# A change to a kernel

A Trainium2 kernel in raw Bass. Each change is traced through the code before it is run; then its result is given, and at the end why.

## The inputs

From the reference program:

~~~python
kernel_name = 'mk_decoder_preln_d2_seqx_r8_f68a12'
~~~

The reference program's inputs, by name, type and shape:

~~~text
x: float32 [32, 64, 256]
ctx_512: float32 [32, 64, 64]
L0_attn_W_Q: float32 [16, 256, 128]
L0_attn_W_K: float32 [16, 256, 128]
L0_attn_W_V: float32 [16, 256, 128]
L0_attn_W_O: float32 [16, 128, 256]
L0_attn_b_Q: float32 [16, 128]
L0_attn_b_K: float32 [16, 128]
L0_attn_b_V: float32 [16, 128]
L0_attn_b_O: float32 [256]
L0_ffn_ln1_w: float32 [256]
L0_ffn_ln2_w: float32 [256]
L0_ffn_Wq: float32 [256, 256]
L0_ffn_Wk: float32 [256, 256]
L0_ffn_Wv: float32 [256, 256]
L0_ffn_Wo: float32 [256, 256]
L0_ffn_A: float32 [256, 16]
L0_ffn_B: float32 [16, 1024]
L0_ffn_W_in_base: float32 [1024, 256]
L0_ffn_W_up_base: float32 [1024, 256]
L0_ffn_W_down: float32 [256, 1024]
L1_attn_W_mem: float32 [256, 288]
L1_attn_conv_k: float32 [4, 1, 288]
L1_attn_W_q: float32 [256, 512]
L1_attn_theta: float32 [1, 1, 32, 8, 8]
L1_attn_decay_slopes: float32 [28]
L1_attn_anchor_slopes: float32 [4]
L1_attn_score_scale: float32 [32]
L1_attn_W_re: float32 [32, 8, 48]
L1_attn_W_im: float32 [32, 8, 48]
L1_attn_norm_scale: float32 [1, 1, 32, 8]
L1_attn_W_out: float32 [768, 256]
L1_xattn_q_norm_w: float32 [256]
L1_xattn_k_norm_w: float32 [64]
L1_xattn_w_out: float32 [256, 256]
L1_ffn_gate_W_packed: int32 [2048, 128]
L1_ffn_gate_scales: float32 [2048, 8]
L1_ffn_up_W_packed: int32 [2048, 128]
L1_ffn_up_scales: float32 [2048, 8]
L1_ffn_down_W_packed: int32 [256, 1024]
L1_ffn_down_scales: float32 [256, 64]
~~~

## The kernel

This version passes the check below. Parts that the changes do not touch are left out, as marked.

~~~python
from contextlib import ExitStack
import numpy as np
import concourse.bass as bass
from concourse import mybir
STAGES = "123456"
ALU = mybir.AluOpType
ACT = mybir.ActivationFunctionType
F32 = mybir.dt.float32
F32R = mybir.dt.float32r
I32 = mybir.dt.int32
AX_X = mybir.AxisListType.X
P = 128
B, S, D = 32, 64, 256
TOK = B * S
NT = TOK // P
NC = D // P
EPS_LN = 1e-5
# ... lines 18 to 24 stand in the diff
    for name, n in sizes:
        out[name] = (at, n)
        at += n
    return out, at
def constants():
    cols, width = constant_columns()
    c = np.zeros((P, width), np.float32)
    def put(name, a):
        at, n = cols[name]
        c[:, at:at + n] = np.asarray(a, np.float32).reshape(P, n) if np.ndim(a) else a
    p = np.arange(P)
    put("ident", np.eye(P))
    put("tri", (p[:, None] <= p[None, :]) & (p[:, None] // S == p[None, :] // S))
    seen = np.arange(S)[None, :] <= (p % S)[:, None]
    put("mask_L0", np.where(seen, BIG, -1e5 * np.sqrt(128.0)))
# ... lines 40 to 45 stand in the diff
    put("rope_cos", np.concatenate([np.cos(ang), np.cos(ang)], 1))
    put("rope_sin", np.concatenate([-np.sin(ang), np.sin(ang)], 1))
    l = np.arange(512) % S
    put("age", np.where(p[:, None] < 28, -(S - 1 - l)[None, :], -l[None, :]))
    put("blk_k", p[:, None] // 8 == np.arange(16)[None, :])
    put("eps_ln", EPS_LN)
# ... lines 52 to 59 left out
def run_steps(eng, n, parts, unroll=2, head=None):
    last = max(lag for _, lag in parts)
    if head is None:
        head = unroll * (1 + -(-(last + 2) // unroll))
    turns = (n - head) // unroll
    if turns < 2:
        head, turns = n + last, 0
    def step(s):
        for part, lag in parts:
# ... lines 69 to 81 left out
def wait(eng, sem, value):
    if isinstance(value, int) and value <= 0:
        return
    eng.wait_ge(sem, value)
# ... lines 86 to 89 left out
        self.nc, self.ins, self.ctx = nc, ins, ctx
        self.cols, width = constant_columns()
# ... lines 92 to 95 left out
    def c(self, name, rows=P):
        at, n = self.cols[name]
        return self.const[0:rows, at:at + n]
class Room:
# ... lines 100 to 103 left out
    def sb(self, name, shape, dt=F32):
        return self.ctx.enter_context(self.nc.sbuf_tensor(f"{self.tag}_{name}", shape, dt))
    def ps(self, name, shape):
        return self.ctx.enter_context(self.nc.psum_tensor(f"{self.tag}_{name}", shape, F32))
    def sems(self, *names):
        made = [Room.kept.enter_context(self.nc.semaphore(f"{self.tag}_{n}")) for n in names]
        Room.used += made
        return made
def run_stage(core, stage):
    nc = core.nc
    with ExitStack() as ctx:
        Room.kept, Room.used = ctx, []
        stage(core)
        block = ctx.enter_context(nc.Block())
        numbers = sorted(s.num for s in Room.used)
        @block.sync
        def _(sp):
            first = 0
            for n in range(1, len(numbers) + 1):
# ... lines 123 to 129 stand in the diff
        stats, ready = core.stats, core.stats_ready
        core.stats_ready = False
        std = room.sb("std", [P, NT])
        half = room.sb("half", [P, NT])
        square = room.sb("square", [P, NT])
        root = room.sb("root", [P, NT])
        inv = room.sb("inv", [P, NT])
        stats_done, mv_done, std_done, rstd_done, square_done, root_done, inv_done = room.sems(
            "stats_done", "mv_done", "std_done", "rstd_done", "square_done", "root_done", "inv_done")
        block = ctx.enter_context(nc.Block())
        if prefetch:
# ... lines 141 to 146 stand in the diff
                for t in range(NT):
                    nc.vector.bn_stats(stats[:, t, :], core.x[:, t, :]).then_inc(stats_done, 1)
                dve.wait_ge(stats_done, NT)
            for t in range(NT):
                nc.vector.bn_aggr(mv[:, t, :], stats[:, t, :]).then_inc(mv_done, 1)
            dve.wait_ge(std_done, 1)
            nc.vector.reciprocal(rstd[:, :], std[:, :]).then_inc(rstd_done, 1)
# ... lines 154 to 157 left out
            nc.vector.tensor_tensor(half[:, :], mv[:, :, 1], rstd[:, :], ALU.mult).then_inc(square_done, 1)
            dve.wait_ge(square_done, 1)
            nc.vector.tensor_tensor(square[:, :], half[:, :], rstd[:, :], ALU.mult).then_inc(square_done, 1)
            dve.wait_ge(root_done, 1)
            nc.vector.reciprocal(inv[:, :], root[:, :]).then_inc(inv_done, 1)
            dve.wait_ge(inv_done, 1)
            nc.vector.tensor_tensor(factor[:, :], inv[:, :], rstd[:, :], ALU.mult).then_inc(inv_done, 1)
        @block.scalar
        def _(act):
            act.wait_ge(mv_done, NT)
            nc.scalar.activation(std[:, :], mv[:, :, 1], ACT.Sqrt, bias=core.c("eps_ln")).then_inc(std_done, 1)
            if rms_eps is not None:
                act.wait_ge(square_done, 2)
                nc.scalar.activation(root[:, :], square[:, :], ACT.Sqrt, bias=core.c(rms_eps)).then_inc(root_done, 1)
PARTS = ((0, 0), (0, 1), (1, 0))
def split_tokens(core, parts, mv, factor, tag, column_step=1, beside=None):
    nc = core.nc
    with ExitStack() as ctx:
        room = Room(nc, ctx, tag)
        xn = room.sb("xn", [P, 4, D])
        turned = room.ps("turned", [P, 4, 512])
        xn_done, turned_done, high_done, low_done = room.sems("xn_done", "turned_done", "high_done", "low_done")
        block = ctx.enter_context(nc.Block())
        def rows(t):
            return turned[:, t % 4, 0:D].rearrange("p (c q) -> p c q", c=NC)
        @block.vector
        def _(dve):
# ... lines 185 to 188 left out
            for t in range(NT):
                if t >= 4:
                    dve.wait_ge(turned_done, t - 3)
                nc.vector.tensor_scalar(xn[:, t % 4, :], core.x[:, t, :], mv[:, t, 0:1], factor[:, t:t + 1],
                                        ALU.subtract, ALU.mult).then_inc(xn_done, 1)
# ... lines 194 to 199 left out
            def _(pool):
                beside(pool)
        @block.scalar
        def _(act):
            for t in range(NT):
                act.wait_ge(turned_done, t + 1)
                nc.scalar.activation(parts[:, 0, :, t, :], rows(t), ACT.Copy).then_inc(high_done, 1)
        @block.tensor
        def _(pe):
            for t in range(NT):
                pe.wait_ge(xn_done, t + 1)
                wait(pe, low_done, t - 3)
                for c in range(NC):
                    cols = slice(c, D, 2) if column_step == 2 else slice(c * P, (c + 1) * P)
                    last = nc.tensor.transpose(turned[:, t % 4, c * P:(c + 1) * P], xn[:, t % 4, cols],
                                               core.c("ident"))
                last.then_inc(turned_done, 1)
def stage_L0_attention(core):
    nc, ins = core.nc, core.ins
    H, E = 16, 128
    G = 4
    TG = NT // G
    U = H * G
    SCALE = float(1.0 / np.sqrt(np.float32(E)))
    with ExitStack() as octx:
        oroom = Room(nc, octx, "s1")
        xnT = oroom.sb("xnT", [P, 2, NC, NT, P], F32R)
        mv = oroom.sb("mv", [P, NT, 2])
        rstd = oroom.sb("rstd", [P, NT])
# ... lines 229 to 234 left out
        (w_in0, w_in1, bias_in0, bias_in1, bo_in, o_full, w_low, wv_in, wv_low) = oroom.sems(
            "w_in0", "w_in1", "bias_in0", "bias_in1", "bo_in", "o_full", "w_low", "wv_in", "wv_low")
        w_in, bias_in = (w_in0, w_in1), (bias_in0, bias_in1)
        def load(sp, h, rnd, slot):
# ... lines 239 to 261 left out
        with ExitStack() as ctx:
# ... lines 263 to 266 left out
            sc = room.sb("sc", [P, TG, S])
            ex = room.sb("ex", [P, TG, S])
            mx = room.sb("mx", [P, TG])
            sm = room.sb("sm", [P, TG])
            rs = room.sb("rs", [P, TG])
            prob = room.sb("prob", [P, TG, P])
            probT = room.sb("probT", [P, TG * P])
# ... lines 274 to 277 left out
            s_ps = room.ps("s_ps", [P, 512])
            pT_ps = room.ps("pT_ps", [P, 512])
            z_ps = room.ps("z_ps", [P, 512])
            o_ps = room.ps("o_ps", [P, 2, 512])
# ... lines 282 to 289 left out
            def _(sp):
                run_steps(sp, H, [(lambda h, rnd, slot: None if isinstance(h, int) and h < 2 else load(sp, h, rnd, slot),
                                   0)], unroll=2)
            @block.tensor
            def _(pe):
                def weights(slot, part, m, c):
                    return w_parts[:, slot, part, m, c * E:(c + 1) * E]
                def values(u, g, half):
# ... lines 298 to 307 left out
                def project(u, rnd, k):
                    g, slot = k % G, k // G
# ... lines 310 to 326 left out
                def scores(u, rnd, k):
# ... lines 328 to 336 left out
                def turn(u, rnd, k):
                    pe.wait_ge(prob_done, u + 1)
                    wait(pe, pT_out, u)
                    for t in range(TG):
                        last = nc.tensor.transpose(pT_ps[:, t * P:(t + 1) * P], prob[:, t, :], core.c("ident"))
                    last.then_inc(pT_full, 1)
                def weigh(u, rnd, k):
                    pe.wait_ge(pT_out, u + 1)
                    pe.wait_ge(v_out, u + k % G + (2 if k < G else -2))
                    wait(pe, z_low, u)
                    for t in range(TG):
                        last = nc.tensor.matmul(z_ps[:, t * P:(t + 1) * P], v[:, k % G, t, k // G, :],
                                                probT[:, t * P:(t + 1) * P], start=True, stop=True)
                    last.then_inc(z_full, 1)
# ... lines 351 to 361 left out
            def _(act):
                def split_high(u, rnd, k):
                    if k % G != 1:
                        return
                    slot = k // G
# ... lines 367 to 377 left out
                def exponent(u, rnd, k):
                    act.wait_ge(shifted, u + 1)
                    nc.scalar.activation(ex[:, :, :], sc[:, :, :], ACT.Exp, scale=SCALE).then_inc(exped, 1)
                def probT_copy(u, rnd, k):
                    act.wait_ge(pT_full, u + 1)
                    nc.scalar.activation(probT[:, :], pT_ps[:, :], ACT.Copy).then_inc(pT_out, 1)
# ... lines 384 to 388 left out
                    def part(u, rnd, k):
                        if k >= G:
                            return
                        act.wait_ge(v_full, u + k + half + 1)
                        nc.scalar.activation(v[:, k, 2 * half:2 * half + 2, :, :],
                                             v_ps[:, :].rearrange("p (t h e) -> p t h e", t=2, h=2), ACT.Copy) \
                            .then_inc(v_out, 1)
# ... lines 396 to 404 left out
            def _(pool):
                def split_low(h, rnd, slot):
                    pool.wait_ge(w_high, h + 1)
                    nc.gpsimd.tensor_tensor(w_parts[:, slot, 1, :, :], w_raw[:, slot, :, :], w_parts[:, slot, 0, :, :],
                                            ALU.subtract).then_inc(w_low, 1)
                    if slot == 0:
                        pool.wait_ge(wv_high, rnd + 1)
                        nc.gpsimd.tensor_tensor(wv_parts[:, 1, :, :, :], wv_raw[:, :, :, :], wv_parts[:, 0, :, :, :],
                                                ALU.subtract).then_inc(wv_low, 1)
                run_steps(pool, H, [(split_low, 0)])
            @block.vector
            def _(dve):
                nc.vector.memset(prob[:, :, :], 0.0).then_inc(zeroed, 1)
                dve.wait_ge(zeroed, 1)
# ... lines 419 to 421 left out
                last.then_inc(zeroed, 1)
                dve.wait_ge(zeroed, 2)
                def z_low_part(u, rnd, k):
                    dve.wait_ge(z_high, u + 1)
                    nc.vector.scalar_tensor_tensor(out=zT[:, 1, :], in0=z_ps[:, :], scalar=bias[:, k // G, 2:3],
                                                   in1=zT[:, 0, :], op0=ALU.add, op1=ALU.subtract).then_inc(z_low, 1)
                def shift(u, rnd, k):
                    dve.wait_ge(s_full, u + 1)
# ... lines 430 to 433 left out
                    nc.vector.tensor_reduce(mx[:, :], sc[:, :, :], AX_X, ALU.max).then_inc(maxed, 1)
                    dve.wait_ge(maxed, u + 1)
                    nc.vector.tensor_tensor(sc[:, :, :], sc[:, :, :], mx[:, :].unsqueeze(2).to_broadcast([P, TG, S]),
                                            ALU.subtract).then_inc(shifted, 1)
                def add_out(u, rnd, k):
                    dve.wait_ge(o_full, u + 1)
# ... lines 440 to 447 left out
                def normalise(u, rnd, k):
                    dve.wait_ge(exped, u + 1)
                    nc.vector.tensor_reduce(sm[:, :], ex[:, :, :], AX_X, ALU.add).then_inc(summed, 1)
                    dve.wait_ge(summed, u + 1)
                    nc.vector.reciprocal(rs[:, :], sm[:, :]).then_inc(inverted, 1)
                    dve.wait_ge(inverted, u + 1)
                    for b in range(2):
                        rows = slice(b * S, (b + 1) * S)
                        last = nc.vector.tensor_tensor(prob[rows, :, b * S:(b + 1) * S], ex[rows, :, :],
                                                       rs[rows, :].unsqueeze(2).to_broadcast([S, TG, S]), ALU.mult)
                    last.then_inc(prob_done, 1)
                run_steps(dve, U, [(shift, 3), (normalise, 3), (z_low_part, 4), (add_out, 5)], unroll=8)
                core.stats_ready = True
# ... lines 461 to 640 stand in the diff
    H, E, R = 16, 16, 16
    PAIRS = H // 2
    KV = H if own else 4
    with ExitStack() as ctx:
        room = Room(nc, ctx, tag)
        zt = room.sb("zt", [P, 2, NC, P])
# ... lines 647 to 649 left out
        vrow = room.sb("vrow", [P, 2, 2, KV * E])
        qT = room.sb("qT", [P, 2, NC, P])
        kbd = room.sb("kbd", [P, 2, NC, 2, 2, S])
        vbd = room.sb("vbd", [P, 2, 2, PAIRS if own else KV, 2, E])
        sc = room.sb("sc", [P, H, S])
        ex = room.sb("ex", [P, 2, H, S])
        mx = room.sb("mx", [P, H])
        sm = room.sb("sm", [P, H])
        rs = room.sb("rs", [P, 2, H])
        probT = room.sb("probT", [P, 2, PAIRS // 2, P])
        att = room.sb("att", [P, 2, D])
        attT = room.sb("attT", [P, NC, P])
        th = room.sb("th", [R, P])
        s_ps = room.ps("s_ps", [P, 4, 512])
        pT_ps = room.ps("pT_ps", [P, 512])
# ... lines 665 to 667 left out
        o_ps, f_ps = of_ps[:, 0:D], of_ps[:, D:2 * D]
        def upto(n):
            return min(n, NT) if isinstance(n, int) else n
        (ready, y_done, y_added, v_in0, v_in1, qk_full, v_full, q_out, kbd_done, vbd_done, s_full, masked, maxed,
         shifted, exped, summed, inverted, pT_full, pT_out, o_full, att_done, aT_full, aT_out, f_full, tanhed,
         f_out, zeroed) = room.sems(
# ... lines 674 to 676 left out
        v_in = (v_in0, v_in1)
        block = ctx.enter_context(nc.Block())
        if not own:
            @block.sync
            def _(sp):
                def load(i, rnd, slot):
                    wait(sp, vbd_done, i - 1)
                    for half in range(2):
                        sp.dma_start(vrow[half * S:(half + 1) * S, slot, :, :],
                                     ins["ctx_512"].rearrange("b k d -> k b d")[:, bass.ds(i * 2, 2), :]) \
                            .then_inc(v_in[slot], 16)
                run_steps(sp, NT, [(load, 0)])
        @block.vector
        def _(dve):
            nc.vector.memset(vbd[:, :, :, :, :, :], 0.0).then_inc(zeroed, 1)
# ... lines 692 to 712 left out
            def spread_values(i, rnd, k):
# ... lines 714 to 717 left out
                for half in range(2):
                    rows = slice(half * S, (half + 1) * S)
# ... lines 720 to 726 left out
            def shift(i, rnd, k):
# ... lines 728 to 739 left out
            def denominators(i, rnd, k):
                dve.wait_ge(exped, i + 1)
                wait(dve, att_done, i - 1)
                nc.vector.tensor_reduce(sm[:, :], ex[:, k, :, :], AX_X, ALU.add).then_inc(summed, 1)
                dve.wait_ge(summed, i + 1)
                nc.vector.reciprocal(rs[:, k, :], sm[:, :]).then_inc(inverted, 1)
            def attended(i, rnd, k):
# ... lines 747 to 810 left out
        def _(act):
# ... lines 812 to 819 left out
            def exponent(i, rnd, k):
                act.wait_ge(shifted, i + 1)
                wait(act, pT_full, 2 * (i - 1))
                wait(act, summed, i - 1)
                nc.scalar.activation(ex[:, k, :, :], sc[:, :, :], ACT.Exp, scale=0.25).then_inc(exped, 1)
            def probT_copy(half):
                def part(i, rnd, k):
                    act.wait_ge(pT_full, 2 * i + half + 1)
                    nc.scalar.activation(probT[:, half, :, :], pT_ps[:, :].rearrange("p (b q) -> p b q", q=P),
                                         ACT.Copy).then_inc(pT_out, 1)
                return part
# ... lines 831 to 842 left out
        def _(pe):
# ... lines 844 to 867 left out
                    nc.tensor.transpose(qk_ps[:, c * P:(c + 1) * P], zt[:, k, c, :], core.c("ident"))
# ... lines 869 to 872 left out
            def scores(i, rnd, k):
# ... lines 874 to 943 left out
def feed_forward(core, tag, zT, gate_w, up_w, down_w, F, kind, mod=None, prepare=None, stats=False):
    nc = core.nc
    FC = F // P
    G = 4
    TG = NT // G
    U = G * FC
    with ExitStack() as ctx:
        room = Room(nc, ctx, tag)
# ... lines 952 to 956 left out
        o_ps = room.ps("o_ps", [P, TG, 512])
# ... lines 958 to 960 left out
        block = ctx.enter_context(nc.Block())
# ... lines 962 to 977 left out
            def part(u, rnd, f):
                if isinstance(u, int) and u < FC:
                    for j in ((0, 1, 2, 3) if u == 0 else (u + 3,)):
                        if j <= FC:
                            work(eng, j)
            return [(part, 0)]
        @block.sync
        def _(sp):
            if prepare:
                prepare.load(sp)
# ... lines 988 to 1057 left out
        def _(pool):
            def low(u, rnd, f):
                pool.wait_ge(high_done, u + 1)
                wait(pool, used, u - 1)
                nc.gpsimd.tensor_tensor(hid_parts[:, f % 2, 1, :], hid[:, f % 2, :], hid_parts[:, f % 2, 0, :],
                                        ALU.subtract).then_inc(low_done, 1)
            run_steps(pool, U, (step_of(prepare.gpsimd, pool) if prepare else []) + [(low, 0)], unroll=FC)
def stage_L0_ffn(core):
    nc, ins = core.nc, core.ins
    F, R = 1024, 16
    with ExitStack() as ctx:
        room = Room(nc, ctx, "s3")
        mv = room.sb("mv", [P, NT, 2])
        rstd = room.sb("rstd", [P, NT])
        factor = room.sb("factor", [P, NT])
# ... lines 1073 to 1086 left out
        high_done, low_done, zeroed = room.sems("high_done", "low_done", "zeroed")
# ... lines 1088 to 1105 left out
            def _(pe):
                pe.wait_ge(w_in, 16 * (len(loads) + 4))
                for ci in range(NC):
                    for co in range(NC):
                        last = nc.tensor.matmul(wa_ps[:, ci, 0:R], w["wo"][:, co, ci * P:(ci + 1) * P],
                                                w["A"][:, co, :], start=(co == 0), stop=(co == NC - 1))
                last.then_inc(wa_full, 1)
# ... lines 1113 to 1151 left out
        core.stats_ready = True
def stage_L1_attention(core):
    nc, ins = core.nc, core.ins
    K, KQ, M, H = 32, 4, 8, 8
# ... lines 1156 to 1158 left out
    GROUPS, TG = 4, NT // 4
# ... lines 1160 to 1167 left out
        oroom = Room(nc, octx, "s4")
        mv = oroom.sb("mv", [P, NT, 2])
        rstd = oroom.sb("rstd", [P, NT])
# ... lines 1171 to 1184 left out
            xT = room.sb("xT", [P, 2, NC, NT, P], F32R)
# ... lines 1186 to 1391 left out
            o_ps = room.ps("o_ps", [P, 512])
# ... lines 1393 to 1455 left out
                def add(u, i, half):
                    if half == 0:
                        return
                    dve.wait_ge(o_full, i + 1)
                    nc.vector.tensor_tensor(core.x[:, bass.ds(i, 1), :], core.x[:, bass.ds(i, 1), :],
                                            o_ps[:, D:2 * D].unsqueeze(1), ALU.add).then_inc(added, 1)
# ... lines 1462 to 1526 left out
                        last = nc.tensor.transpose(o_ps[:, n_ * P:(n_ + 1) * P], outs[:, half, n_, :], core.c("ident"))
# ... lines 1528 to 1558 left out
def stage_L1_cross(core):
    nc, ins = core.nc, core.ins
    KV, E = 4, 16
    W = KV * E
    with ExitStack() as ctx:
        room = Room(nc, ctx, "s5")
        mv = room.sb("mv", [P, NT, 2])
        rstd = room.sb("rstd", [P, NT])
        factor = room.sb("factor", [P, NT])
# ... lines 1568 to 1570 left out
        with ExitStack() as sctx:
# ... lines 1572 to 1580 left out
            def load_context(sp):
                sp.dma_start(raw[:, :, :], ins["ctx_512"].rearrange("(t b) k d -> (b k) t d", b=2)) \
                    .then_inc(loaded, 16)
                sp.dma_start(kw[:, :], ins["L1_xattn_k_norm_w"].rearrange("(a n) -> a n", a=1).to_broadcast([P, W])) \
                    .then_inc(loaded, 16)
                sp.dma_start(qw[:, :], ins["L1_xattn_q_norm_w"].rearrange("(a n) -> a n", a=1).to_broadcast([P, D])) \
                    .then_inc(loaded, 16)
                sp.dma_start(wo[:, :, :], ins["L1_woT"].rearrange("(c p) n -> p c n", p=P)).then_inc(loaded, 16)
# ... lines 1589 to 1591 left out
            def _(act):
                act.wait_ge(step_done, 2)
                nc.scalar.activation(root[:, :], ss[:, :], ACT.Sqrt, bias=core.c("eps_rms5"), scale=1.0 / W) \
                    .then_inc(rooted, 1)
# ... lines 1596 to 1619 left out
                nc.vector.tensor_tensor(kf, kf, core.c("rope_cos").unsqueeze(1).to_broadcast([P, NT * KV, E]),
                                        ALU.mult).then_inc(step_done, 1)
# ... lines 1622 to 1624 left out
class Dequantised:
    def __init__(self, nc, room, ins, F, minus_4, minus_12):
        self.nc, self.ins, self.pieces = nc, ins, 2 * F // D
# ... lines 1628 to 1630 left out
        self.scale = room.sb("scale", [P, 2, 3, D])
# ... lines 1632 to 1635 left out
        self.half = room.sb("half", [P, 2, 3, D])
# ... lines 1637 to 1651 left out
    def load(self, sp, steps=None):
        for k in steps or range(2, self.pieces // 2):
            wait(sp, self.scaled, 2 * (k - 1))
            sp.dma_start(self.packed[:, k % 2, :, :], self.ins["codes"][k]).then_inc(self.arrived[k % 2], 16)
            sp.dma_start(self.scale[:, k % 2, :, :], self.ins["scale_rows"][k]).then_inc(self.arrived[k % 2], 16)
    def vector(self, dve, j):
# ... lines 1658 to 1675 left out
        if j:
            j -= 1
            s = j % 2
            dve.wait_ge(self.summed, j + 1)
# ... lines 1680 to 1685 left out
    def scalar(self, act, j):
        nc = self.nc
        if j < self.pieces:
# ... lines 1689 to 1693 left out
            nc.scalar.activation(self.over6[:, s, :, :], self.code[:, s, :, :], ACT.Relu, bias=self.minus_12,
                                 scale=2.0).then_inc(self.overs, 1)
        if j:
            j -= 1
            act.wait_ge(self.full_done, j + 1)
            nc.scalar.activation(self.filled(0, j), self.over[:, j % 2, :, :], ACT.Copy).then_inc(self.high_done, 1)
    def gpsimd(self, pool, j):
        nc = self.nc
        if j < self.pieces:
            s = j % 2
            pool.wait_ge(self.overs, 2 * (j + 1))
            nc.gpsimd.tensor_tensor(self.over[:, s, :, :], self.over[:, s, :, :], self.over6[:, s, :, :], ALU.add) \
                .then_inc(self.summed, 1)
# ... lines 1707 to 1714 left out
def stage_L1_ffn(core):
    nc, ins = core.nc, core.ins
    F = 2048
    with ExitStack() as ctx:
        room = Room(nc, ctx, "s6")
        mv = room.sb("mv", [P, NT, 2])
        rstd = room.sb("rstd", [P, NT])
        zT = room.sb("zT", [P, 2, NC, NT, P], F32R)
        w = Dequantised(nc, Room(nc, ctx, "s6w"), ins, F, core.c("minus_4"), core.c("minus_12"))
        token_stats(core, mv, rstd, "s6n", prefetch=w.first_loads)
        split_tokens(core, zT, mv, rstd, "s6t", column_step=2)
        feed_forward(core, "s6f", zT, w.gate, w.up, w.down, F, ACT.Gelu_apprx_tanh, prepare=w)
def columns_by_parity(a):
    return a.reshape(a.shape[0], 8, P, 2).transpose(0, 1, 3, 2).reshape(a.shape[0], -1)
def by_steps(*matrices):
# ... lines 1730 to 1737 stand in the diff
    "WinT": lambda i: i["L0_ffn_W_in_base"].T,
    "WupT": lambda i: i["L0_ffn_W_up_base"].T,
    "WdownT": lambda i: i["L0_ffn_W_down"].T,
    "taps": lambda i: np.pad(i["L1_attn_conv_k"][:, 0, :].T, ((0, 96), (0, 0))),
    "slopes": lambda i: np.concatenate([i["L1_attn_decay_slopes"], i["L1_attn_anchor_slopes"]]),
    "norm_T": lambda i: i["L1_attn_norm_scale"].reshape(2, P).T,
# ... lines 1744 to 1746 left out
                                i["L1_ffn_down_W_packed"].T.reshape(8, P, D).transpose(1, 0, 2)),
    "scale_rows": lambda i: by_steps(np.repeat(columns_by_parity(i["L1_ffn_gate_scales"].T), 16, 0),
                                     np.repeat(columns_by_parity(i["L1_ffn_up_scales"].T), 16, 0),
                                     np.repeat(i["L1_ffn_down_scales"].T.reshape(8, 8, 1, D), 16, 2)
                                     .reshape(8, P, D).transpose(1, 0, 2)),
    "ln_ffn": lambda i: np.stack([i["L0_ffn_ln1_w"], i["L0_ffn_ln2_w"]]),
# ... lines 1753 to 1759 stand in the diff
def decoder(nc, ins, out):
    with ExitStack() as ctx:
        core = Core(nc, ctx, ins)
        run_stage(core, load)
        for n, stage in STAGE.items():
# ... lines 1765 to 1767 left out
def load(core):
    with ExitStack() as ctx:
        (x_in,) = Room(core.nc, ctx, "ld").sems("x_in")
        block = ctx.enter_context(core.nc.Block())
        @block.sync
        def _(sp):
            sp.dma_start(core.x[:, :, :], core.ins["x"].rearrange("(t p) d -> p t d", p=P)).then_inc(x_in, 16)
            sp.dma_start(core.const[:, :], core.ins["const"]).then_inc(x_in, 16)
            sp.wait_ge(x_in, 32)
def store(core, out):
    with ExitStack() as ctx:
        (stored,) = Room(core.nc, ctx, "st").sems("stored")
        block = ctx.enter_context(core.nc.Block())
        @block.sync
        def _(sp):
            sp.dma_start(out.rearrange("(t p) d -> p t d", p=P), core.x[:, :, :]).then_inc(stored, 16)
            sp.wait_ge(stored, 16)
# ... lines 1785 to 1799 left out
    ins, given = {}, {}
# ... lines 1801 to 1808 left out
~~~

## The check

Each version is built for the chip and then run in the instruction-level simulator with its race detector on. The run must end, and the outputs must be finite and agree with the reference within bounds. A version can fail by a data race, a semaphore race, a deadlock, NaN or inf, wrong values, a read of memory that it has not written, or a refusal by the build. The simulator fills memory that was never written with NaN and refuses most reads of bytes that still belong to an earlier tile. The race detector takes semaphore waits and drains, with what follows from them, as order. Queue order serves between TensorE's matmuls and transposes, except in the row-tile case below; on another engine it does not order a compute instruction's write after an earlier compute instruction's read, whatever the distance. It also counts as data races, when nothing orders them, two engines on one PSUM bank and 32-partition quadrant, reads included; two matmuls from different row tiles of one tiling mode into one bank and quadrant; and two Pool instructions in which different Q7 cores both read or both write the same 16 partitions, the cores being counted from each operand's start partition. A wait on an engine's compute instruction covers its earlier compute instructions. Most reads of SBUF or PSUM bytes last written under another tensor's name are refused, padding included.

## Change 1, to the kernel above

~~~diff
--- before.py
+++ after.py
@@ -18,7 +18,7 @@
 BIG = 3.0e38
 def constant_columns():
     sizes = [("ident", P), ("tri", P), ("mask_L0", S), ("mask_ffn", S), ("mask_L1", S),
-             ("blk8", 4), ("blk16", 2), ("rope_cos", 16), ("rope_sin", 16),
+             ("blk8", 4), ("half2", 2), ("blk16", 2), ("rope_cos", 16), ("rope_sin", 16),
              ("age", 512), ("blk_k", 16), ("eps_ln", 1), ("eps_rms", 1), ("eps_rms5", 1), ("half_pi", 1),
              ("round", 1), ("minus_4", 1), ("minus_12", 1), ("one", 1)]
     at, out = 0, {}
@@ -40,6 +40,7 @@
     put("mask_ffn", np.where(seen, BIG, -BIG))
     put("mask_L1", np.where(seen, BIG, -4e30))
     put("blk8", (p[:, None] % 32) // 8 == np.arange(4)[None, :])
+    put("half2", p[:, None] // S == np.arange(2)[None, :])
     put("blk16", (p[:, None] % 32) // 16 == np.arange(2)[None, :])
     inv = np.float32(1.0) / np.float32(10000.0) ** (np.arange(0, 16, 2, dtype=np.float32) / np.float32(16))
     ang = (p % S).astype(np.float32)[:, None] * inv[None, :]
@@ -123,7 +124,7 @@
                 if n == len(numbers) or numbers[n] != numbers[n - 1] + 1:
                     sp.sem_clear(range(numbers[first], numbers[n - 1] + 1))
                     first = n
-def token_stats(core, mv, rstd, tag, rms_eps=None, factor=None, prefetch=None):
+def token_stats(core, mv, rstd, tag, rms_eps=None, factor=None, prefetch=None, beside=None):
     nc = core.nc
     with ExitStack() as ctx:
         room = Room(nc, ctx, tag)
@@ -141,6 +142,10 @@
             @block.sync
             def _(sp):
                 prefetch(sp)
+        if beside:
+            @block.gpsimd
+            def _(pool):
+                beside(pool)
         @block.vector
         def _(dve):
             if not ready:
@@ -461,180 +466,196 @@
 def stage_L0_cross(core):
     nc, ins = core.nc, core.ins
     E, KV, GQ = 8, 8, 4
-    HEADS = KV * GQ
+    HEADS = 16
+    PAIRS = HEADS // 2
+    U = 2 * NT
+    CHUNK = 4
     SCALE = float(1.0 / np.sqrt(8.0))
     with ExitStack() as octx:
         oroom = Room(nc, octx, "s2")
         mv = oroom.sb("mv", [P, NT, 2])
         rstd = oroom.sb("rstd", [P, NT])
-        token_stats(core, mv, rstd, "s2n")
+        krep = oroom.sb("krep", [P, NT, 2, 2, S])
+        vrow = oroom.sb("vrow", [P, NT, 2, KV * E])
+        vbd = oroom.sb("vbd", [P, 2, 2, KV, 2, E + 1])
+        loads = oroom.sems("in0", "in1", "in2", "in3")
+        (zeroed,) = oroom.sems("zeroed")
+        def load_context(sp):
+            for n in range(NT // CHUNK):
+                tiles = slice(n * CHUNK, (n + 1) * CHUNK)
+                sp.dma_start(krep[:, tiles, :, :, :].rearrange("p t r b s -> p t (r b s)"),
+                             ins["ctx_rep4"][tiles, :, :].rearrange("t p n -> p t n")).then_inc(loads[n], 16)
+                for half in range(2):
+                    sp.dma_start(vrow[half * S:(half + 1) * S, tiles, :, :].rearrange("k t b d -> k (t b) d"),
+                                 ins["ctx_512"].rearrange("b k d -> k b d")[:, 2 * n * CHUNK:2 * (n + 1) * CHUNK, :]) \
+                        .then_inc(loads[n], 16)
+        def ones_column(pool):
+            nc.gpsimd.tensor_copy(vbd[:, :, :, :, :, E].rearrange("p k b v h -> p (k b v) h"),
+                                  core.c("half2").unsqueeze(1).to_broadcast([P, 4 * KV, 2])).then_inc(zeroed, 1)
+        token_stats(core, mv, rstd, "s2n", prefetch=load_context, beside=ones_column)
         with ExitStack() as ctx:
             room = Room(nc, ctx, "s2")
-            krep = room.sb("krep", [P, 2, 4, S])
-            vrow = room.sb("vrow", [P, 2, 2, KV * E])
-            kbd = room.sb("kbd", [P, 2, 4, GQ, S])
-            vbd = room.sb("vbd", [P, 2, KV, 2, 2, E])
-            xn = room.sb("xn", [P, 2, 4, 2, 2, GQ * E])
-            xT = room.sb("xT", [P, 2, 4, P])
+            xn = room.sb("xn", [P, 2, D])
+            xT = room.sb("xT", [P, 2, 2, P])
+            kbd = room.sb("kbd", [P, 2, 2, 2, GQ, S])
             sc = room.sb("sc", [P, HEADS, S])
             ex = room.sb("ex", [P, 2, HEADS, S])
             mx = room.sb("mx", [P, HEADS])
-            sm = room.sb("sm", [P, HEADS])
-            rs = room.sb("rs", [P, 2, HEADS])
-            probT = room.sb("probT", [P, 2, 8, P])
-            att = room.sb("att", [P, D])
+            rs = room.sb("rs", [P, HEADS])
+            probT = room.sb("probT", [P, 2, PAIRS, P])
+            att = room.sb("att", [P, 2, HEADS * E])
             s_ps = room.ps("s_ps", [P, 4, 512])
             pT_ps = room.ps("pT_ps", [P, 2, 512])
             x_ps = room.ps("x_ps", [P, 512])
             o_ps = room.ps("o_ps", [P, 512])
-            (k_in0, k_in1, v_in0, v_in1, xn_done, x_full, x_out, kbd_done, vbd_done, s_full, maxed, shifted, exped,
-             summed, inverted, pT_full, pT_out, o_full, att_done, att_mid, zeroed) = room.sems(
-                "k_in0", "k_in1", "v_in0", "v_in1", "xn_done", "x_full", "x_out", "kbd_done", "vbd_done", "s_full",
-                "maxed", "shifted", "exped", "summed", "inverted", "pT_full", "pT_out", "o_full", "att_done",
-                "att_mid", "zeroed")
-            k_in, v_in = (k_in0, k_in1), (v_in0, v_in1)
+            (xn_done, x_full, x_out, kbd_done, vbd_done, s_full, maxed, shifted, exped, pT_full, pT_out, o_full,
+             inverted, att_done, added) = room.sems(
+                "xn_done", "x_full", "x_out", "kbd_done", "vbd_done", "s_full", "maxed", "shifted", "exped",
+                "pT_full", "pT_out", "o_full", "inverted", "att_done", "added")
             block = ctx.enter_context(nc.Block())
-            @block.sync
-            def _(sp):
-                def load(i, rnd, slot):
-                    wait(sp, kbd_done, i - 1)
-                    sp.dma_start(krep[:, slot:slot + 1, :, :], ins["ctx_rep8"][bass.ds(i, 1), :, :, :]
-                                 .rearrange("t p m k -> p t m k")).then_inc(k_in[slot], 16)
-                    wait(sp, vbd_done, i - 1)
-                    for half in range(2):
-                        sp.dma_start(vrow[half * S:(half + 1) * S, slot, :, :],
-                                     ins["ctx_512"].rearrange("b k d -> k b d")[:, bass.ds(i * 2, 2), :]) \
-                            .then_inc(v_in[slot], 16)
-                run_steps(sp, NT, [(load, 0)])
+            def scores_of():
+                return s_ps[:, :, 0:GQ * S].rearrange("p m (g s) -> p m g s", s=S)
+            def attended_of():
+                return o_ps[:, 0:HEADS * (E + 1)].rearrange("p (h e) -> p h e", e=E + 1)
+            @block.gpsimd
+            def _(pool):
+                pool.wait_ge(zeroed, 1)
+                def operands(u, rnd, n):
+                    i, r, k = u // 2, u % 2, u // 2 % 2
+                    if r:
+                        return
+                    wait(pool, x_full, i - 1)
+                    nc.gpsimd.tensor_scalar(xn[:, k, :], core.x[:, i, :], mv[:, i, 0:1], rstd[:, i:i + 1],
+                                            ALU.subtract, ALU.mult).then_inc(xn_done, 1)
+                    pool.wait_ge(loads[i // CHUNK], 48)
+                    wait(pool, s_full, 2 * (i - 1))
+                    nc.gpsimd.tensor_tensor(
+                        kbd[:, k, :, :, :, :].rearrange("p r b g s -> p (r b) g s"),
+                        krep[:, i, :, :, :].rearrange("p r b s -> p (r b) s").unsqueeze(2)
+                        .to_broadcast([P, 4, GQ, S]),
+                        core.c("blk8").unsqueeze(1).unsqueeze(3).to_broadcast([P, 4, GQ, S]),
+                        ALU.mult).then_inc(kbd_done, 1)
+                def values(u, rnd, n):
+                    i, r, k = u // 2, u % 2, u // 2 % 2
+                    if r:
+                        return
+                    wait(pool, o_full, 2 * (i - 1))
+                    nc.gpsimd.tensor_tensor(
+                        vbd[:, k, :, :, :, 0:E].rearrange("p b v h d -> p (b v) h d"),
+                        vrow[:, i, :, :].rearrange("p b (v d) -> p (b v) d", d=E).unsqueeze(2)
+                        .to_broadcast([P, 2 * KV, 2, E]),
+                        core.c("half2").unsqueeze(1).unsqueeze(3).to_broadcast([P, 2 * KV, 2, E]),
+                        ALU.mult).then_inc(vbd_done, 1)
+                def add(u, rnd, n):
+                    i, r = u // 2, u % 2
+                    cols = slice(r * P, (r + 1) * P)
+                    pool.wait_ge(att_done, u + 1)
+                    nc.gpsimd.tensor_tensor(core.x[:, i, cols], core.x[:, i, cols], att[:, u % 2, :], ALU.add) \
+                        .then_inc(added, 1)
+                run_steps(pool, U, [(add, 5), (operands, 0), (values, 3)], unroll=2, head=U + 5)
             @block.vector
             def _(dve):
-                nc.vector.memset(vbd[:, :, :, :, :, :], 0.0).then_inc(zeroed, 1)
-                nc.vector.memset(xn[:, :, :, :, :, :], 0.0).then_inc(zeroed, 1)
-                dve.wait_ge(zeroed, 2)
-                def normalise(i, rnd, k):
-                    wait(dve, x_full, i - 1)
-                    for b in range(2):
-                        rows = slice(b * S, (b + 1) * S)
-                        last = nc.vector.tensor_scalar(
-                            xn[rows, k, :, :, b, :].rearrange("p m r n -> p r m n"),
-                            core.x[rows, bass.ds(i, 1), :].rearrange("p t (r m n) -> p (t r) m n", r=2, m=4),
-                            mv[rows, bass.ds(i, 1), 0:1], rstd[rows, bass.ds(i, 1)], ALU.subtract, ALU.mult)
-                    last.then_inc(xn_done, 1)
-                def spread_values(i, rnd, k):
-                    dve.wait_ge(v_in[k], (rnd + 1) * 32)
-                    for half in range(2):
-                        rows = slice(half * S, (half + 1) * S)
-                        last = nc.vector.tensor_copy(
-                            vbd[rows, k, :, :, half, :].rearrange("p v b d -> p b v d"),
-                            vrow[rows, k, :, :].rearrange("p b (v d) -> p b v d", d=E))
-                    last.then_inc(vbd_done, 1)
-                def shift(i, rnd, k):
-                    dve.wait_ge(s_full, i + 1)
-                    s = s_ps[:, :, :].rearrange("p j (h s) -> p (j h) s", s=S)
-                    nc.vector.tensor_reduce(mx[:, :], s, AX_X, ALU.max).then_inc(maxed, 1)
-                    dve.wait_ge(maxed, i + 1)
-                    wait(dve, exped, i)
-                    nc.vector.tensor_tensor(sc[:, :, :], s, mx[:, :].unsqueeze(2).to_broadcast([P, HEADS, S]),
-                                            ALU.subtract).then_inc(shifted, 1)
-                def denominators(i, rnd, k):
-                    dve.wait_ge(exped, i + 1)
-                    nc.vector.tensor_reduce(sm[:, :], ex[:, k, :, :], AX_X, ALU.add).then_inc(summed, 1)
-                    dve.wait_ge(summed, i + 1)
-                    nc.vector.reciprocal(rs[:, k, :], sm[:, :]).then_inc(inverted, 1)
-                def add(i, rnd, k):
-                    dve.wait_ge(o_full, i + 1)
-                    dve.wait_ge(inverted, i + 1)
-                    wait(dve, att_done, i)
-                    for b in range(2):
-                        rows = slice(b * S, (b + 1) * S)
-                        last = nc.vector.tensor_tensor(
-                            att[rows, :].rearrange("p (n h d) -> p n h d", h=2, d=E),
-                            o_ps[rows, :].rearrange("p (n b h d) -> p n b h d", b=2, h=2, d=E)[:, :, b, :, :],
-                            rs[rows, k, :].rearrange("p (n h) -> p n h", h=2).unsqueeze(3)
-                            .to_broadcast([S, HEADS // 2, 2, E]), ALU.mult)
-                    last.then_inc(att_mid, 1)
-                    dve.wait_ge(att_mid, i + 1)
-                    nc.vector.tensor_tensor(core.x[:, bass.ds(i, 1), :], core.x[:, bass.ds(i, 1), :],
-                                            att[:, :].unsqueeze(1), ALU.add).then_inc(att_done, 1)
-                run_steps(dve, NT, [(normalise, 0), (add, 4), (denominators, 2), (spread_values, 2), (shift, 1)])
-            @block.gpsimd
-            def _(pool):
-                def spread(i, rnd, k):
-                    pool.wait_ge(k_in[k], (rnd + 1) * 16)
-                    wait(pool, s_full, i - 1)
-                    for m in range(4):
-                        last = nc.gpsimd.tensor_tensor(
-                            kbd[:, k, m, :, :], krep[:, k, m, :].unsqueeze(1).to_broadcast([P, GQ, S]),
-                            core.c("blk8").unsqueeze(2).to_broadcast([P, GQ, S]), ALU.mult)
-                    last.then_inc(kbd_done, 1)
-                run_steps(pool, NT, [(spread, 0)])
+                def shift(u, rnd, n):
+                    dve.wait_ge(s_full, u + 1)
+                    nc.vector.tensor_reduce(mx[:, :].rearrange("p (m g) -> p m g", m=4), scores_of(), AX_X, ALU.max) \
+                        .then_inc(maxed, 1)
+                    dve.wait_ge(maxed, u + 1)
+                    wait(dve, exped, u)
+                    nc.vector.tensor_tensor(
+                        sc[:, :, :].rearrange("p (m g) s -> p m g s", m=4), scores_of(),
+                        mx[:, :].rearrange("p (m g) -> p m g", m=4).unsqueeze(3).to_broadcast([P, 4, GQ, S]),
+                        ALU.subtract).then_inc(shifted, 1)
+                def attended(u, rnd, n):
+                    dve.wait_ge(o_full, u + 1)
+                    nc.vector.reciprocal(rs[:, :].unsqueeze(2), attended_of()[:, :, E:E + 1]).then_inc(inverted, 1)
+                    dve.wait_ge(inverted, u + 1)
+                    wait(dve, added, u - 1)
+                    nc.vector.tensor_tensor(att[:, u % 2, :].rearrange("p (h e) -> p h e", e=E),
+                                            attended_of()[:, :, 0:E],
+                                            rs[:, :].unsqueeze(2).to_broadcast([P, HEADS, E]), ALU.mult) \
+                        .then_inc(att_done, 1)
+                run_steps(dve, U, [(shift, 3), (attended, 5)], unroll=2, head=U + 5)
             @block.scalar
             def _(act):
-                def xT_copy(i, rnd, k):
+                def exponent(u, rnd, n):
+                    act.wait_ge(shifted, u + 1)
+                    wait(act, pT_full, 2 * (u - 1))
+                    nc.scalar.activation(ex[:, u % 2, :, :], sc[:, :, :], ACT.Exp, scale=SCALE).then_inc(exped, 1)
+                def probT_copy(half):
+                    def part(u, rnd, n):
+                        act.wait_ge(pT_full, 2 * u + half + 1)
+                        wait(act, o_full, u - 1)
+                        nc.scalar.activation(probT[:, u % 2, 4 * half:4 * half + 4, :],
+                                             pT_ps[:, half, :].rearrange("p (n q) -> p n q", q=P), ACT.Copy) \
+                            .then_inc(pT_out, 1)
+                    return part
+                def xT_copy(u, rnd, n):
+                    i, r, k = u // 2, u % 2, u // 2 % 2
+                    if r:
+                        return
                     act.wait_ge(x_full, i + 1)
-                    wait(act, s_full, i - 1)
-                    nc.scalar.activation(xT[:, k, :, :], x_ps[:, :].rearrange("p (m q) -> p m q", m=4), ACT.Copy) \
+                    wait(act, s_full, 2 * (i - 1))
+                    nc.scalar.activation(xT[:, k, :, :], x_ps[:, 0:D].rearrange("p (r q) -> p r q", r=2), ACT.Copy) \
                         .then_inc(x_out, 1)
-                def exponent(i, rnd, k):
-                    act.wait_ge(shifted, i + 1)
-                    wait(act, pT_full, 2 * (i - 1))
-                    wait(act, inverted, i - 1)
-                    nc.scalar.activation(ex[:, k, :, :], sc[:, :, :], ACT.Exp, scale=SCALE).then_inc(exped, 1)
-                def probT_copy(half):
-                    def part(i, rnd, k):
-                        act.wait_ge(pT_full, 2 * i + half + 1)
-                        wait(act, o_full, i) if half else None
-                        nc.scalar.activation(probT[:, half, :, :], pT_ps[:, :, :].rearrange("p a (b q) -> p (a b) q", q=P),
-                                             ACT.Copy).then_inc(pT_out, 1)
-                    return part
-                run_steps(act, NT, [(xT_copy, 1), (probT_copy(0), 3), (probT_copy(1), 3), (exponent, 1)])
+                run_steps(act, U, [(exponent, 4), (probT_copy(1), 5), (xT_copy, 2), (probT_copy(0), 4)], unroll=2,
+                          head=U + 5)
             @block.tensor
             def _(pe):
-                def turn_x(i, rnd, k):
+                pe.wait_ge(zeroed, 1)
+                def turn_x(u, rnd, n):
+                    i, r, k = u // 2, u % 2, u // 2 % 2
+                    if r:
+                        return
                     pe.wait_ge(xn_done, i + 1)
                     wait(pe, x_out, i)
-                    for m in range(4):
-                        last = nc.tensor.transpose(x_ps[:, m * P:(m + 1) * P], xn[:, k, m, :, :, :].rearrange("p r b n -> p (r b n)"),
+                    for c in range(2):
+                        last = nc.tensor.transpose(x_ps[:, c * P:(c + 1) * P], xn[:, k, c * P:(c + 1) * P],
                                                    core.c("ident"))
                     last.then_inc(x_full, 1)
-                def scores(i, rnd, k):
+                def scores(u, rnd, n):
+                    i, r, k = u // 2, u % 2, u // 2 % 2
                     pe.wait_ge(x_out, i + 1)
                     pe.wait_ge(kbd_done, i + 1)
-                    wait(pe, shifted, i)
-                    for kv in range(KV):
-                        r, m = kv // 4, kv % 4
-                        rows = slice(r * S, (r + 1) * S)
-                        last = nc.tensor.matmul(
-                            s_ps[:, kv // 2, kv % 2 * GQ * S:(kv % 2 + 1) * GQ * S], xT[rows, k, m, :],
-                            kbd[rows, k, m, :, :].rearrange("p g s -> p (g s)"), start=True, stop=True)
+                    wait(pe, shifted, u)
+                    for b in range(2):
+                        for m in range(4):
+                            rows = slice(32 * m, 32 * m + 32)
+                            last = nc.tensor.matmul(s_ps[b * S:(b + 1) * S, m, 0:GQ * S],
+                                                    xT[rows, k, r, b * S:(b + 1) * S],
+                                                    kbd[rows, k, r, b, :, :].rearrange("p g s -> p (g s)"),
+                                                    start=True, stop=True)
                     last.then_inc(s_full, 1)
                 def turn(half):
-                    def part(i, rnd, k):
-                        pe.wait_ge(exped, i + 1)
-                        wait(pe, pT_out, 2 * i + half)
-                        for n in range(8):
-                            pair = half * 8 + n
-                            last = nc.tensor.transpose(
-                                pT_ps[:, n // 4, (n % 4) * P:(n % 4 + 1) * P],
-                                ex[:, k, 2 * pair:2 * pair + 2, :].rearrange("p h s -> p (h s)"), core.c("ident"))
+                    def part(u, rnd, n):
+                        pe.wait_ge(exped, u + 1)
+                        wait(pe, pT_out, 2 * u - 1 + half)
+                        for m in range(4):
+                            pair = half * 4 + m
+                            last = nc.tensor.transpose(pT_ps[:, half, m * P:(m + 1) * P],
+                                                       ex[:, u % 2, 2 * pair:2 * pair + 2, :]
+                                                       .rearrange("p h s -> p (h s)"), core.c("ident"))
                         last.then_inc(pT_full, 1)
                     return part
                 def weigh(half):
-                    def part(i, rnd, k):
-                        pe.wait_ge(pT_out, 2 * i + half + 1)
+                    def part(u, rnd, n):
+                        i, r, k = u // 2, u % 2, u // 2 % 2
+                        pe.wait_ge(pT_out, 2 * u + half + 1)
                         if half == 0:
-                            wait(pe, att_mid, i)
+                            wait(pe, att_done, u)
                             pe.wait_ge(vbd_done, i + 1)
-                        for n in range(8):
-                            pair = half * 8 + n
-                            last = nc.tensor.matmul(
-                                o_ps[:, pair * 4 * E:(pair + 1) * 4 * E], probT[:, half, n, :],
-                                vbd[:, k, pair // 2, :, :, :].rearrange("p b h d -> p (b h d)"), start=True, stop=True)
+                        for m in range(4):
+                            pair = half * 4 + m
+                            for b in range(2):
+                                last = nc.tensor.matmul(
+                                    o_ps[b * S:(b + 1) * S, pair * 2 * (E + 1):(pair + 1) * 2 * (E + 1)],
+                                    probT[:, u % 2, pair, b * S:(b + 1) * S],
+                                    vbd[:, k, b, 4 * r + pair // 2, :, :].rearrange("p h d -> p (h d)"),
+                                    start=True, stop=True)
                         if half:
                             last.then_inc(o_full, 1)
                     return part
-                run_steps(pe, NT, [(turn_x, 1), (turn(0), 3), (scores, 1), (turn(1), 3), (weigh(0), 3),
-                                   (weigh(1), 3)])
+                run_steps(pe, U, [(scores, 3), (weigh(0), 5), (turn(0), 4), (weigh(1), 5), (turn(1), 4),
+                                  (turn_x, 2)], unroll=2, head=U + 5)
 def attention16(core, mode, tag, mv, rstd, factor, w, zT=None, mT=None, beside=None):
     nc, ins = core.nc, core.ins
     own = mode == "ffn"
@@ -1730,8 +1751,8 @@
     return np.stack([m.reshape(P, 8, D).transpose(1, 0, 2) for m in matrices], 2)
 LAYOUTS = {
     "bias_L0": lambda i: np.stack([i["L0_attn_b_Q"], i["L0_attn_b_K"], i["L0_attn_b_V"]], 2),
-    "ctx_rep8": lambda i: np.repeat(i["ctx_512"].reshape(NT, 2, S, 2, 4, 1, 8), 4, 5)
-        .transpose(0, 3, 1, 5, 6, 4, 2).reshape(NT, P, 4, S),
+    "ctx_rep4": lambda i: np.repeat(i["ctx_512"].reshape(NT, 2, S, 2, 4, 1, 8), 4, 5)
+        .transpose(0, 4, 5, 6, 3, 1, 2).reshape(NT, P, 4 * S),
     "WqT": lambda i: i["L0_ffn_Wq"].T,
     "WkT": lambda i: i["L0_ffn_Wk"].T,
     "WvT": lambda i: i["L0_ffn_Wv"].T,
@@ -1753,7 +1774,7 @@
 }
 USED = {"x", "const", "bias_L0", "L0_attn_b_O", "L0_attn_W_Q", "L0_attn_W_K", "L0_attn_W_V",
         "L0_attn_W_O",
-        "ctx_512", "ctx_rep8", "WqT", "WkT", "WvT", "WinT", "WupT", "WdownT", "L0_ffn_Wo", "L0_ffn_A",
+        "ctx_512", "ctx_rep4", "WqT", "WkT", "WvT", "WinT", "WupT", "WdownT", "L0_ffn_Wo", "L0_ffn_A",
         "L0_ffn_B", "ln_ffn", "L1_attn_W_mem", "L1_attn_W_q", "taps", "slopes", "norm_T",
         "L1_attn_score_scale", "L1_attn_theta", "L1_attn_W_re", "L1_attn_W_im", "L1_attn_W_out", "L1_woT",
         "L1_xattn_k_norm_w", "L1_xattn_q_norm_w", "codes", "scale_rows"}
~~~

### Trace

1. Hunks in order.
   - Constants: a two-column `half2` is added after `blk8`, and `put` fills it.
   - `token_stats`: a new `beside` runs as a gpsimd program in its block.
   - `stage_L0_cross`: work is split into U = 32 half-tile units (tile i = u//2, half r = u%2). `krep`, `vrow` and `vbd` move to the outer room. Loads are prefetched on `in0..in3`, and a ones column is written to `vbd`.
   - Pool takes over normalising, both spreads and the add. DVE keeps `shift` and `attended`.
   - PSUM is `s_ps` 4 banks, `pT_ps` 2, `x_ps` 1, `o_ps` 1.
   - Layouts: `ctx_rep8` becomes `ctx_rep4`.

2. Constants. The old test `p // S == arange(2)` gives [128, 2], which fits the two columns. `constant_columns` feeds both the array and the width, so the two agree. The `const` tensor grows by 8 bytes per partition.

3. Layout. `ctx_rep4` reshapes to (t, b, s, r, m, g, e) and transposes by (0,4,5,6,3,1,2) to (t, m, g, e, r, b, s). That is [NT, 128, 256], with partition p = 32m + 8g + e.
   - `krep[:, tiles]` viewed as `p t (r b s)` is [128, 4, 256], so it matches.
   - `xn` is now plain D, so chunk r transposed puts query column 32m + 8g + e on the same partition p. `blk8` keeps g = (p%32)//8.
   - Thus bank m, column (g, s) holds head 16r + 4m + g against its key head 4r + m. The heads agree with the old code.

4. Values. `vrow[half*S+k, t, b, :]` holds the same keys in both halves; columns 2·4n to 2·4(n+1) of `b` are tiles 4n to 4n+3.
   - `values` multiplies by `half2`, so row half h keeps only slot h and the other slot is a written zero.
   - `ones_column` fills element E for all 32 (k, b, v) and both h, before any `values`, which writes only `0:E`. All 18 moving columns are therefore written, under the name `vbd`.
   - `weigh` uses key head `4 * r + pair // 2`: pair 7 with r=1 gives 7. The output is 8 pairs × 18 = 144 columns, all written in both partition halves.
   - Column E is the sum of exponentials, at least 1 after the max shift, so the reciprocal is finite.

5. Could the prefetch be read early? Each of the four semaphores gets three DMAs of 16. Pool waits `loads[i // CHUNK], 48`, the full total, so no partial mix can satisfy it. `values(i)` also follows that wait in Pool's program. The buffers live in `oroom`, which outlives the token_stats block.

6. Operand rules. Pool touches only SBUF: `core.x`, `core.const`, `mv`, `rstd`, `xn`, `krep`, `kbd`, `vrow`, `vbd`, `att`. All its operands start at partition 0, so Q7 cores keep their own partitions.
   - The merges `(r b)`, `(b v)` and `(k b v)` are over uniform strides: `vbd` has v step 18 and b step 144 = 8·18. Patterns have at most three free dims.
   - DVE's `shift` and `attended` each take one PSUM tensor, with `mx` or `rs` in SBUF.

7. Row tiles in `scores`: four 32-row tiles write `s_ps`. Do two row tiles share a bank? The output is `s_ps[b*S:(b+1)*S, m, ...]` with rows `32 * m`, so bank m only ever sees row tile m; b selects partitions 0 or 64. The Trainium skill's TensorE page allows starts at 0/32/64/96 and says matmuls complete in program order, so `s_full` on the last one covers all eight. `weigh` uses full 128 rows, one row tile, with outputs in separate quadrants for b=0 and b=1. Each group is one matmul, so nothing accumulates.

8. `run_steps` with `head=U + 5` = 37: (32−37)//2 is below 2, so `head, turns = n + last, 0`. Everything is unrolled with integer u, and `core.x[:, i, :]` and `loads[i // CHUNK]` are legal. The printed call order gives u = s − lag.

9. First trips.
   - Pool s0: operands(0). PE s2: turn_x tile 0. ACT s2: xT_copy. PE s3: scores(0), s_full 1. DVE s3: shift(0), shifted 1.
   - PE s4: scores(1) needs shifted 1; turn(0) of u0 needs exped 1 (ACT s4, first part); turn(1) of u0 waits 0; turn_x tile 1 needs x_out 1 and xn_done 2 (Pool s2).
   - ACT s4: exponent(0), xT_copy tile 1 (x_full 2), then probT half 0 (pT_full 1).
   - PE s5: scores(2) needs shifted 2, x_out 2, kbd_done 2; weigh(0) needs pT_out 1 and vbd_done 1 (Pool s3); turn(0) of u1 needs exped 2 and pT_out 1; weigh(1) needs pT_out 2 from ACT s5, which comes after exponent(1) only. o_full becomes 1.
   - DVE s5: shift(2), attended(0). Pool s5: add(0).

10. Middle and last trips. At Pool step 2i, operands(i) follows add(2i−5), which needs PE step 2i; turn_x(i) is at PE step 2i+2. `s_full 2(i-1)` is scores(2i−3), PE step 2i. values(i) at Pool step 2i+3 follows add(2i−2), needing weigh of PE step 2i+3, and is consumed at PE step 2i+5. At PE step s, scores(s−3) needs shift(s−4) of DVE step s−1. At s=36 only probT half 1, weigh(31), attended(31) and add(31) remain, each fed by the one before. No wait points forward, so a cycle is not found.

11. Slot reuse.
   - `kbd` slot: `s_full` ≥ 2(i−1) covers both units of tile i−2. `vbd`: `o_full` 2(i−1) likewise. `xn`: x_full i−1. `xT`: s_full 2(i−1).
   - `ex`: pT_full 2(u−1) covers both turns of u−2. `probT`: o_full u−1 covers weigh of u−2.
   - `pT_ps` bank 0: turn waits pT_out 2u−1, which is probT half 0 of u−1; bank 1 waits 2u, half 1 of u−1. ACT increments in the order half0(0), half1(0), half0(1), half1(1), since half 1 is listed before half 0, so the counts mean this.
   - `o_ps`: weigh waits att_done u, after both DVE reads. `x_ps`: x_out i. `s_ps`: shifted u.

12. Same-engine write after read. Does the `mx` reduce of unit u race the subtract of u−1? It waits `s_full, u + 1`, and scores(u) waited `shifted, u`, the subtract itself. `rs` of u: o_full u+1 follows att_done u. `att` slot: `added, u - 1` covers add(u−2). `sc`: exped u.

13. `core.x`: operands(i) reads it on Pool, then add(2i) writes it on Pool, and queue order would not serve. The `att_done` wait chains back through o_full, pT_out, exped, shifted, s_full, x_out and x_full to xn_done of tile i, so the read is finished. The last adds end before the next stage by the stage's block end, whose body is not printed. `mv` and `rstd` cross from the token_stats block to Pool by the same means.

14. No fault was found. The riskiest new access is Pool's in-place write of `core.x` while Pool itself read it earlier, closed by `pool.wait_ge(att_done, u + 1)`; next is the four-way row tiling, closed by bank index m equalling row tile m. Residual doubt lies with a builder limit on the 32-row by 64-column matmuls or Pool's `tensor_scalar`. The forecast is a pass.

Verdict before the run: it passes the check (chance of passing: 83 in 100).

### Result

The version passed the check. It also gave the right result on a Trainium2 chip.

## Why change 1 passed

A near version deadlocked:

~~~text
DeadlockException: Deadlock detected!
simulate(): machine quiescent with 11 timeline(s) still parked — deadlock:
  Core 0: DVE waits for PL, PL waits for PE, PE waits for DVE.
  The program has branches, so an instruction said to be still to come may never run.
  Core 0: DVE is stuck at I-3255 (TensorTensor, kernel.py:569): s2_added (Sem170) is 0 and must be >= 1. PL I-3070 (TensorTensor, kernel.py:549) would add 1, but comes 1 instruction after I-3068, where PL is stuck; 31 more instructions would add to it.
[cut]
~~~

From that version to this one:

~~~diff
--- before.py
+++ after.py
@@ -536,4 +536,8 @@
                         core.c("blk8").unsqueeze(1).unsqueeze(3).to_broadcast([P, 4, GQ, S]),
                         ALU.mult).then_inc(kbd_done, 1)
+                def values(u, rnd, n):
+                    i, r, k = u // 2, u % 2, u // 2 % 2
+                    if r:
+                        return
                     wait(pool, o_full, 2 * (i - 1))
                     nc.gpsimd.tensor_tensor(
@@ -549,5 +553,5 @@
                     nc.gpsimd.tensor_tensor(core.x[:, i, cols], core.x[:, i, cols], att[:, u % 2, :], ALU.add) \
                         .then_inc(added, 1)
-                run_steps(pool, U, [(operands, 0), (add, 6)], unroll=2, head=U + 6)
+                run_steps(pool, U, [(add, 5), (operands, 0), (values, 3)], unroll=2, head=U + 5)
             @block.vector
             def _(dve):
~~~

The riskiest part is the loop of waits through the double-buffered `att` and `vbd`. `attended(u)` has `wait(dve, added, u - 1)`. `weigh` has `wait(pe, att_done, u)`. `values` has `wait(pool, o_full, 2 * (i - 1))`. Pool also runs `add`, so its program order closes or opens the loop.

In the near version that `o_full` wait sat inside `operands` at lag 0, ahead of `add` at lag 6. At step 6, `operands` for i=3 wants o_full 4, which is `weigh` of u=3. That wants att_done 3, `attended(2)`, which wants added 1. The first add came next on the stuck queue. The message agrees: `s2_added` is 0, must be at least 1, and I-3070 comes one instruction after I-3068. That I-3068 is held by this `o_full` wait is likely; the message does not name it.

`(add, 5), (operands, 0), (values, 3)` keeps it right. Tile 3's values run at step 9, behind adds 0 to 4, and u=0 is added at step 5. The `operands` left behind wait only on `loads`, `x_full` and `s_full`, none of which needs a later add. The deciding rule comes from the code: a wait must not precede, on one queue, the increment it depends on.

The trace in hindsight. Step 10 decided it: it places `values(i)` at Pool step 2i+3, after add(2i−2), and finds no forward wait. It never follows `values`' own `o_full` wait through `att_done` to `added`; recounted, tile 3 needs added 1, which step 5 supplies, so its conclusion holds. Step 14 names the `core.x` write as riskiest instead.

Step 1 is false in "Pool takes over normalising, both spreads and the add": the `kbd` spread was already on `nc.gpsimd`, so of the two spreads only the values spread moved. Step 2 calls the test `p // S == arange(2)` old, but the diff adds it. The other counts hold on recount.

Step 13 leaned on the unprinted block end. The build and the run settle step 14's doubts about 32-row by 64-column matmuls and Pool's `tensor_scalar`; the chip's right result bears both operations out there.

To carry over. To carry over: when work moves onto a queue that also frees a double buffer, follow each buffer-reuse wait through the other engines to the increment it needs, and check that this increment stands earlier in that queue at the first step where every wait on that path is live.
